# A change to a kernel

A Trainium2 kernel in Tile. Each change is traced through the code before it is run; then its result is given, and at the end why.

## The reference

~~~python
import numpy as np
import jax
import jax.numpy as jnp
def _softmax(x, axis=-1):
    return jax.nn.softmax(x, axis=axis)
def _gelu(x):
    return jax.nn.gelu(x, approximate=True)
def _silu(x):
    return jax.nn.silu(x)
def _sigmoid(x):
    return jax.nn.sigmoid(x)
def _layernorm(x, axis=-1, eps=1e-05):
    m = jnp.mean(x, axis=axis, keepdims=True)
    v = jnp.var(x, axis=axis, keepdims=True)
    return (x - m) / jnp.sqrt(v + eps)
def _scatter_add(tgt, idx, src, axis=0):
    return tgt.at[idx].add(src)
def _segment_sum(src, seg, n):
    return jax.ops.segment_sum(src, seg, n)
kernel_name = 'mk_gnn_preln_d1_gnn_r8_bad59f'
def setup_inputs(seed: int=0):
    np.random.seed(seed)
    _w = jnp.asarray
    def _rec_inputs():
        import jax
        import jax.numpy as jnp
        _gk = jax.random.key(seed)
        x = -0.0003713 + 1 * jax.random.normal(jax.random.fold_in(_gk, 1), (12500, 256), jnp.float32)
        src = jax.random.randint(jax.random.fold_in(_gk, 2), (200000,), 0, 12500, jnp.int32)
        dst = jnp.minimum((12500 * jax.random.uniform(jax.random.fold_in(_gk, 3), (200000,)) ** 2.0).astype(jnp.int32), 99999)
        _o = jnp.argsort(dst, stable=True)
        src = src[_o]
        dst = dst[_o]
        return (x, src, dst)
    x, src, dst = _rec_inputs()
    def _L0_gnn_setup():
        import jax, jax.numpy as jnp
        import numpy as np
        N, HID, HEADS = (6250, 256, 8)
        D = HID // HEADS
        E = 100000
        def _gnn_layer(x, edge_index, Wq, bq, Wk, bk, Wv, bv, Wskip, bskip, gamma, beta):
            n = x.shape[0]
            src, dst = (edge_index[0], edge_index[1])
            q = (x @ Wq + bq).reshape(n, HEADS, D)
            k = (x @ Wk + bk).reshape(n, HEADS, D)
            v = (x @ Wv + bv).reshape(n, HEADS, D)
            logits = jnp.einsum('ehd,ehd->eh', q[dst], k[src]) / jnp.sqrt(jnp.float32(D))
            seg_max = jax.ops.segment_max(logits, dst, num_segments=n)
            expv = jnp.exp(logits - seg_max[dst])
            denom = jax.ops.segment_sum(expv, dst, num_segments=n)
            attn = expv / denom[dst]
            agg = jax.ops.segment_sum(attn[:, :, None] * v[src], dst, num_segments=n)
            out = agg.reshape(n, HID) + (x @ Wskip + bskip)
            h = jax.nn.gelu(out, approximate=False)
            y = x + h
            mu = jnp.mean(y, axis=-1, keepdims=True)
            var = jnp.var(y, axis=-1, keepdims=True)
            return (y - mu) / jnp.sqrt(var + 1e-05) * gamma + beta
        key = jax.random.key(seed)
        ks = jax.random.split(key, 12)
        s = 0.02
        x = jax.random.normal(ks[0], (N, HID), dtype=jnp.float32)
        edge_index = jax.random.randint(ks[1], (2, E), 0, N, dtype=jnp.int64)
        Wq = jax.random.normal(ks[2], (HID, HID), dtype=jnp.float32) * s
        bq = jnp.zeros((HID,), dtype=jnp.float32)
        Wk = jax.random.normal(ks[3], (HID, HID), dtype=jnp.float32) * s
        bk = jnp.zeros((HID,), dtype=jnp.float32)
        Wv = jax.random.normal(ks[4], (HID, HID), dtype=jnp.float32) * s
        bv = jnp.zeros((HID,), dtype=jnp.float32)
        Wskip = jax.random.normal(ks[5], (HID, HID), dtype=jnp.float32) * s
        bskip = jnp.zeros((HID,), dtype=jnp.float32)
        gamma = jnp.ones((HID,), dtype=jnp.float32)
        beta = jnp.zeros((HID,), dtype=jnp.float32)
        return {'x': x, 'edge_index': edge_index, 'Wq': Wq, 'bq': bq, 'Wk': Wk, 'bk': bk, 'Wv': Wv, 'bv': bv, 'Wskip': Wskip, 'bskip': bskip, 'gamma': gamma, 'beta': beta}
    _L0_gnn_all = _L0_gnn_setup()
    _L0_gnn_in = {k: v for k, v in _L0_gnn_all.items() if k in ('Wq', 'bq', 'Wk', 'bk', 'Wv', 'bv', 'Wskip', 'bskip', 'gamma', 'beta')}
    del _L0_gnn_all
    return {'x': x, 'src': src, 'dst': dst, 'L0_gnn_Wq': _L0_gnn_in['Wq'], 'L0_gnn_bq': _L0_gnn_in['bq'], 'L0_gnn_Wk': _L0_gnn_in['Wk'], 'L0_gnn_bk': _L0_gnn_in['bk'], 'L0_gnn_Wv': _L0_gnn_in['Wv'], 'L0_gnn_bv': _L0_gnn_in['bv'], 'L0_gnn_Wskip': _L0_gnn_in['Wskip'], 'L0_gnn_bskip': _L0_gnn_in['bskip'], 'L0_gnn_gamma': _L0_gnn_in['gamma'], 'L0_gnn_beta': _L0_gnn_in['beta']}
def reference(x, src, dst, L0_gnn_Wq, L0_gnn_bq, L0_gnn_Wk, L0_gnn_bk, L0_gnn_Wv, L0_gnn_bv, L0_gnn_Wskip, L0_gnn_bskip, L0_gnn_gamma, L0_gnn_beta):
    import jax
    import jax.numpy as jnp
    def _L0_gnn_ref(x, edge_index, Wq, bq, Wk, bk, Wv, bv, Wskip, bskip, gamma, beta):
        import jax, jax.numpy as jnp
        import numpy as np
        N, HID, HEADS = (6250, 256, 8)
        D = HID // HEADS
        E = 100000
        def _gnn_layer(x, edge_index, Wq, bq, Wk, bk, Wv, bv, Wskip, bskip, gamma, beta):
            n = x.shape[0]
            src, dst = (edge_index[0], edge_index[1])
            q = (x @ Wq + bq).reshape(n, HEADS, D)
            k = (x @ Wk + bk).reshape(n, HEADS, D)
            v = (x @ Wv + bv).reshape(n, HEADS, D)
            logits = jnp.einsum('ehd,ehd->eh', q[dst], k[src]) / jnp.sqrt(jnp.float32(D))
            seg_max = jax.ops.segment_max(logits, dst, num_segments=n)
            expv = jnp.exp(logits - seg_max[dst])
            denom = jax.ops.segment_sum(expv, dst, num_segments=n)
            attn = expv / denom[dst]
            agg = jax.ops.segment_sum(attn[:, :, None] * v[src], dst, num_segments=n)
            out = agg.reshape(n, HID) + (x @ Wskip + bskip)
            h = jax.nn.gelu(out, approximate=False)
            y = x + h
            mu = jnp.mean(y, axis=-1, keepdims=True)
            var = jnp.var(y, axis=-1, keepdims=True)
            return (y - mu) / jnp.sqrt(var + 1e-05) * gamma + beta
        return _gnn_layer(x, edge_index, Wq, bq, Wk, bk, Wv, bv, Wskip, bskip, gamma, beta)
    edge_index = jnp.stack([src, dst])
    h = jnp.maximum(_layernorm(x, axis=-1), 0.0)
    x = x + _L0_gnn_ref(h, edge_index, L0_gnn_Wq, L0_gnn_bq, L0_gnn_Wk, L0_gnn_bk, L0_gnn_Wv, L0_gnn_bv, L0_gnn_Wskip, L0_gnn_bskip, L0_gnn_gamma, L0_gnn_beta)
    return x
~~~

## The kernel

This version passes the check below. Parts that the changes do not touch are left out, as marked.

~~~python
import math
from contextlib import ExitStack
import concourse.bass as bass
import concourse.tile as tile
from concourse import mybir
from concourse._compat import with_exitstack
from concourse.bass import ds
from concourse.masks import make_identity
F32 = mybir.dt.float32
F32R = mybir.dt.float32r
BF16 = mybir.dt.bfloat16
I32 = mybir.dt.int32
U8 = mybir.dt.uint8
AF = mybir.ActivationFunctionType
# ... lines 15 to 20 stand in the diff
P = 128
HEADS = 8
BIG = 1.0e38
OFF = 1 << 20
EPS = 1e-5
S = 8
K = 3
CH = K * P
WN = 64
# ... lines 30 to 34 left out
SURE = 50
PAD = 127.0
ROOM = 128
QT = 6
IN_RANGE = "every node's number in the tables made on the chip is clamped to the list of nodes"
@with_exitstack
def gnn_kernel(ctx: ExitStack, tc: tile.TileContext, x, src, dst, Wq, bq, Wk, bk, Wv, bv,
               Wskip, bskip, gamma, beta, out):
    nc = tc.nc
    N, HID = x.shape
    E = src.shape[0]
    D = HID // HEADS
    KC = HID // P
    SUMS = HEADS * (D + 1)
    KV = 2 * HID
    NBLK = N // P + 1
    NP = NBLK * P
    NB = next(n for n in (7, 6, 5, 4, 3, 2, 1) if NBLK % n == 0)
    assert HID % P == 0 and NP + P <= OFF and NBLK <= P and N > P
    dram = ctx.enter_context(tc.tile_pool(name="dram", bufs=1, space=DRAM))
    consts = ctx.enter_context(tc.tile_pool(name="consts", bufs=1))
# ... lines 56 to 60 left out
    w_s = consts.tile([P, KC, HID], F32, name="w_s")
# ... lines 62 to 70 left out
    def rows(t, a):
        return nc.scalar.dma_start(t, bass.AP(tensor=a.tensor, offset=a.offset,
                                              ap=[[0, t.shape[0]], [1, HID]]))
    def pieces(b3, b, scale):
        with tc.tile_pool(name="pcs", bufs=1) as pool:
            left = pool.tile([3, 3, HID], F32, name="left")
            t = pool.tile([3, 3, HID], BF16, name="piece")
            own = pool.tile([3, 2], F32, name="piece_of")
# ... lines 79 to 96 left out
    def transposed(pool, psum, h):
# ... lines 98 to 100 left out
        hT = pool.tile([P, KC, P], F32, name="hT")
# ... lines 102 to 112 left out
    def project():
        last, turned, products = None, None, []
# ... lines 115 to 121 left out
        with tc.tile_pool(name="proj_c", bufs=1) as cpool, \
                tc.tile_pool(name="proj", bufs=2) as pool, \
                tc.tile_pool(name="proj_ps", bufs=2, space=PSUM) as psum:
# ... lines 125 to 150 left out
            def prepare(g):
# ... lines 152 to 170 left out
                last = nc.vector.scalar_tensor_tensor(nr[:, :, 0], mv[:, :, 0], -1.0, nr[:, :, 1],
# ... lines 172 to 180 left out
            for g, (b0, n) in enumerate(zip(starts, sizes)):
# ... lines 182 to 199 left out
                for b in range(n):
                    hT, turned = transposed(pool, psum, h[:, b, :])
# ... lines 202 to 235 left out
    def finish(pool, psum, n, xt, sums, weights, h, b_s, bet, o):
# ... lines 237 to 242 left out
        for b in range(n):
            hT, _ = transposed(pool, psum, h[:, b, :])
# ... lines 245 to 262 left out
    NST = -(-(LEN + LEN // 128) // (CH - 1))
# ... lines 264 to 267 left out
    NT = NP + P
    NSLOT = (NBLK + S - 1) // 2 * 2
    assert NSLOT <= P
    pl = ctx.enter_context(tc.tile_pool(name="plan", bufs=1))
# ... lines 272 to 274 left out
    slot_row = pl.tile([1, NSLOT // 2, 4], I32, name="slot_row")
# ... lines 276 to 279 left out
    with tc.tile_pool(name="pln", bufs=1) as pool, tc.tile_pool(name="pln_e", bufs=1) as ep, \
            tc.tile_pool(name="pln_ps", bufs=1, space=PSUM) as psum:
# ... lines 282 to 290 left out
    with branch.Else():
# ... lines 292 to 295 left out
        with tc.tile_pool(name="gfin", bufs=2) as pool, \
                tc.tile_pool(name="gfin_c", bufs=1) as cpool, \
                tc.tile_pool(name="gfin_ps", bufs=2, space=PSUM) as psum:
# ... lines 299 to 302 left out
            for b0 in range(0, NBLK, NB):
                xt = pool.tile([P, NB, HID], F32, name="x_f")
                sums = pool.tile([P, NB, SUMS], F32, name="sums")
# ... lines 306 to 329 left out
def load_edges(nc, pool, a, E, C, fill, name):
    t = pool.tile([P, C], I32, name=name)
    full, rest = divmod(E, C)
# ... lines 333 to 346 left out
def make_plan(tc, pool, ep, psum, src, dst, N, LEN, NST, SLACK, NT, dram, ident, flag, idx, d0_row,
              slot_row, e_tab, pen_tab, products, bytes_x, bytes_row):
    nc = tc.nc
    E = src.shape[0]
    STEP = CH - 1
    C = -(-max(E, (S - 1) * LEN + SLACK + STEP * NST + 1) // P)
# ... lines 353 to 379 left out
    last = pool.tile([NST, S], F32, name="last")
# ... lines 381 to 391 left out
    step = pool.tile([NST, 1], F32, name="step")
    nc.gpsimd.iota(step, pattern=[[0, 1]], base=0, channel_multiplier=STEP,
                   allow_small_or_imprecise_dtypes=True)
# ... lines 395 to 427 left out
    turn = pool.tile([NST, S], F32, name="turn")
# ... lines 429 to 467 left out
    nc.vector.tensor_scalar(full, done, float(P), None, op0=OP.is_ge)
# ... lines 469 to 522 left out
    M = slot_row.shape[1] * 2
# ... lines 524 to 528 left out
    due = pool.tile([1, M], I32, name="due")
    nc.gpsimd.iota(due, pattern=[[1, M // 2], [0, 2]], base=0, channel_multiplier=0)
    nc.vector.tensor_scalar(due, due, FIN_RATE, None, op0=OP.mult)
    nc.vector.tensor_scalar(due, due, 5, None, op0=OP.arith_shift_right)
    late = pool.tile([1, 2, M], F32, name="late")
# ... lines 534 to 599 left out
def make_near(tc, near, near_n, late):
    nc = tc.nc
    with tc.tile_pool(name="near", bufs=1) as pool:
# ... lines 603 to 618 left out
        for out, count, first, w, twice, base in parts:
# ... lines 620 to 645 left out
            if base:
                ends = pool.tile([6 * S, 1], F32, name="near_e")
                nc.vector.tensor_sub(ends, pick[:, 3:4], pick[:, 5:6])
                nc.vector.tensor_scalar(out[:, ::w], grp[:, ::w], ends, None, op0=OP.mult)
def walk_streams(tc, N, HID, NST, KL, many, ident, idx, d0_row, slot_row, near, near_n, e_tab, pen_tab, h_tab,
                 kv_tab, q_pc, table, x, out, w_s, one_row, b_s3, b_o3, gam, eps):
    nc = tc.nc
    KV = kv_tab.shape[1]
    SUMS = HID + HEADS
    D = HID // HEADS
    SH = S * HEADS
    KC = HID // P
    NT = table.shape[1]
    NPAIR = slot_row.shape[1]
    tab = table.rearrange("s n d -> (s n) d")
    latest = {}
    def keep(ins):
        before = latest.get(ins.ins.engine)
        if before is not None:
            tc.add_manual_dep(ins.ins, before, mybir.DependencyInfo(
# ... lines 666 to 674 stand in the diff
        return a.rearrange("n d -> (n d)").bitcast(U8), 4 * d
    def at_byte(a, first, n, used):
        flat, size = a
        first = nc.s_assert_within(first, 0, flat.shape[0] - n * size,
                                   skip_runtime_bounds_check_because=IN_RANGE)
        return flat[ds(first, n * size)].rearrange("(n d) -> n d", d=size)[:, :4 * used]
    x_b, out_b, h_b, q_b, tab_b = (bytes_of(a) for a in (x, out, h_tab, q_pc, tab))
    row_b = [bytes_of(table[s]) for s in range(S)]
    BX, BR = 4 * HID, 4 * KV
    class Pair:
        own, depth = "", 2
        def __init__(self, pool, m, ps_h, ps_o, keep):
            self.pool, self.m, self.ps_h, self.ps_o, self.keep = pool, m, ps_h, ps_o, keep
        def places(self):
            self.sums = self.pool.tile([P, 2, SUMS], F32, name="sums")
# ... lines 690 to 692 left out
            self.g = self.sums.rearrange("p b d -> p (b d)")[:, :2 * HID].rearrange(
                "p (b d) -> p b d", b=2)
            self.y = self.o
        def fetch(self):
            self.places()
            rows = loaded(slot_row[0:1, self.m, 0:4], (S * NT - P) * BR)
            for b in range(2):
                self.rows_of(self.sums[:, b, :], tab_b, rows[2 + b], SUMS)
                self.rows_of(self.x[:, b, :], x_b, rows[b], HID)
                self.rows_of(self.h[:, b, :], h_b, rows[b], HID)
        def rows_of(self, t, tab, first, used):
            self.keep(nc.sync.dma_start(t.bitcast(U8), at_byte(tab, first, P, used)))
        def divisors(self):
            self.den = self.pool.tile([P, 2, HEADS], F32, name="den")
            self.keep(nc.vector.tensor_scalar(self.den, self.sums[:, :, :HEADS], 1e-30, None,
                                              op0=OP.max))
            self.keep(nc.vector.reciprocal(self.den, self.den))
        def turn(self):
            ps = self.ps_h()
            for b in range(2):
# ... lines 713 to 720 stand in the diff
                self.sums[:, :, HEADS:].rearrange("p b (h d) -> p b h d", h=HEADS),
                self.den[:, :, :, None].to_broadcast([P, 2, HEADS, D])))
        def skip(self):
            self.ps = self.ps_o()
            self.keep(nc.tensor.matmul(self.ps, one_row, b_s3, start=True, stop=False,
                                       skip_group_check=True))
            for b in range(2):
                for c in range(KC):
                    self.keep(nc.tensor.matmul(self.ps[:, b, :], self.hT[:, b, c, :], w_s[:, c, :],
                                               start=False, stop=False, skip_group_check=True))
        def add(self):
            for b in range(2):
                self.keep(nc.tensor.matmul(self.ps[:, b, :], ident, self.o[:, b, :], start=False,
                                           stop=True, skip_group_check=True))
        def gelu(self):
            self.keep(nc.scalar.activation(self.g, self.ps, AF.Gelu))
        def stats(self):
            self.keep(nc.vector.tensor_add(self.g, self.g, self.h))
            st = self.pool.tile([P, 2, 6], F32, name="st")
            self.mv = self.pool.tile([P, 2, 2], F32, name="mv" + self.own, bufs=self.depth)
            for b in range(2):
                self.keep(nc.vector.bn_stats(st[:, b, :], self.g[:, b, :]))
            for b in range(2):
                self.keep(nc.vector.bn_aggr(self.mv[:, b, :], st[:, b, :]))
        def root(self):
            self.rstd = self.pool.tile([P, 2], F32, name="rstd" + self.own, bufs=self.depth)
            self.keep(nc.scalar.activation(self.rstd, self.mv[:, :, 1], AF.Sqrt, bias=eps))
        def factors(self):
            self.nm = self.pool.tile([P, 2], F32, name="nm" + self.own, bufs=self.depth)
            self.keep(nc.vector.reciprocal(self.rstd, self.rstd))
            self.keep(nc.vector.scalar_tensor_tensor(self.nm, self.mv[:, :, 0], -1.0, self.rstd,
                                                     op0=OP.mult, op1=OP.mult))
        def normal(self):
            for b in range(2):
                self.keep(nc.scalar.activation(self.g[:, b, :], self.g[:, b, :], AF.Identity,
                                               scale=self.rstd[:, b:b + 1],
                                               bias=self.nm[:, b:b + 1]))
        def shifted(self):
            self.xb = hot_ps.tile([P, 2, HID], F32, name="ps_hot")
            self.keep(nc.tensor.matmul(self.xb, one_row, b_o3, start=True, stop=False,
                                       skip_group_check=True))
            for b in range(2):
                self.keep(nc.tensor.matmul(self.xb[:, b, :], ident, self.x[:, b, :], start=False,
                                           stop=True, skip_group_check=True))
        def scale(self):
            self.keep(nc.vector.tensor_mul(self.g, self.g,
                                           gam[:, None, :].to_broadcast([P, 2, HID])))
            self.keep(nc.vector.tensor_add(self.y, self.g, self.xb))
        def store(self, b):
            if b == 0 and not self.own:
# ... lines 771 to 781 stand in the diff
            self.x = room[:, 2 * SUMS:2 * SUMS + 2 * HID].rearrange("p (b d) -> p b d", b=2)
            self.h = room[:, 2 * SUMS + 2 * HID:2 * SUMS + 4 * HID].rearrange(
                "p (b d) -> p b d", b=2)
            self.o = self.g = self.sums[:, :, HEADS:]
            self.y = self.x
        def fetch_rows(self):
            self.places()
            rows = loaded(slot_row[0:1, self.m, 0:4], (S * NT - P) * BR)
            self.nodes, self.rows = rows[:2], rows[2:]
            for b, node in enumerate(self.nodes):
                self.rows_of(self.x[:, b, :], x_b, node, HID)
                self.rows_of(self.h[:, b, :], h_b, node, HID)
        def fetch_sums(self):
            for b, row in enumerate(self.rows):
                self.rows_of(self.sums[:, b, :], tab_b, row, SUMS)
    rest = []
    with ExitStack() as es:
        def pool_of(name, bufs, **kw):
            return es.enter_context(tc.tile_pool(name=name, bufs=bufs, **kw))
        one = pool_of("wk1", 1)
        gath = pool_of("gath", 1)
        early = pool_of("early", 3)
        hold = pool_of("hold", 2)
        hot = pool_of("hot", 2)
        work = pool_of("work", 2)
        fin = pool_of("fin", 2)
        qe_ps = pool_of("qe_ps", 2, space=PSUM)
        hot_ps = pool_of("hot_ps", 2, space=PSUM)
# ... lines 810 to 816 left out
        for i in range(2):
            t = one.tile([P, S, HEADS], F32, name=f"wden{i}")
            nc.vector.memset(t, 1.0)
            wden.append(t)
        def nodes(c):
            return loaded(d0_row[0:1, c * S:(c + 1) * S], (N - 1) * BR)
        dummy = one.tile([1, 2], F32, name="dummy")
        nc.vector.memset(dummy, 1.0)
        def table_of(function):
            keep(nc.scalar.activation(dummy[:, 1:2], dummy[:, 0:1], function))
        def tiles_of(c):
            return KL if c == NST - 1 else K
        rows = [[gath.tile([P, S, KV], F32, name=f"kv{i}{j}") for j in range(K)] for i in range(2)]
        ORDER = (1, 0, 2)
        turned = xt_ps.tile([P, CH + 2 * SH], F32, name="ps_x")
        step = [dict() for _ in range(NST + 3)]
# ... lines 833 to 863 left out
        def gather_next(c, j, part):
            if 0 <= c < NST - 2 and j < tiles_of(c + 2):
                gather(c + 2, j, range(2 * part, 2 * part + 2), latest[DVE] if part else None)
        def hot_e(c, i):
            if i == 0:
                step[c]["to_e"] = hot.tile([P, QT, CH], F32R, name="to_e")
            ps = hot_ps.tile([P, S * WN], F32, name="ps_hot")
# ... lines 871 to 874 left out
        def hot_n(c, j):
            n = near_n.shape[1]
            if j == 0:
                step[c]["to_n"] = hot.tile([P, K, n], F32, name="to_n", bufs=1)
            ps = hot_ps.tile([P, S * WN], F32, name="ps_hot")[:, :n]
            keep(nc.tensor.matmul(ps, step[c]["et"][:, j * P:(j + 1) * P], near_n, start=True,
                                  stop=True))
            keep(nc.scalar.activation(step[c]["to_n"][:, j, :], ps, AF.Relu, scale=-1.0,
                                      bias=ones))
        def spread(c, j, half):
            g = step[c]
            ps = qe_ps.tile([P, 2, 2, HID], F32, name="ps_qe")
            for a in range(2):
                for b in range(2):
                    i, at, w = rows_of(4 * half + 2 * a + b)
                    keep(nc.tensor.matmul(ps[:, b, a, :],
                                          g["to_e"][at:at + w, i, j * P:(j + 1) * P],
                                          g["qw"][at:at + w, i, :], start=True, stop=True))
            g["qe", half] = ps
        def times(c, j, half):
            g = step[c]
            k = g["kv"][j][:, 4 * half:4 * half + 4, :HID].rearrange("p (a b) d -> p a b d", a=2)
            keep(nc.vector.tensor_tensor(k, g["qe", half].rearrange("p b a d -> p a b d"), k,
                                         op=OP.mult))
        def total(c, j):
            g = step[c]
            if j == 0:
                g["L"] = work.tile([P, K, SH], F32, name="L")
            keep(nc.vector.tensor_reduce(g["L"][:, j, :].rearrange("p (s h) -> p s h", s=S),
                                         g["kv"][j][:, :, :HID].rearrange(
                                             "p s (h d) -> p s h d", h=HEADS),
                                         AX.X, OP.add))
        def turn(c, j):
            g = step[c]
            keep(nc.tensor.transpose(turned[:SH, j * P:(j + 1) * P], g["L"][:, j, :], ident))
            if j == 0:
                keep(nc.scalar.copy(turned[:SH, 0:1],
                                    low0 if c == 0 else step[c - 1]["M"][:, CH - 1:]))
        def maxima(c):
            g = step[c]
            n = tiles_of(c) * P
            X, R, pen = turned[:SH, :n], turned[SH:, :n], g["pen"]
            M = g["M"] = work.tile([SH, CH], F32, name="M")[:, :n]
            W = g["W"] = work.tile([SH, CH], F32, name="W", bufs=1)[:, :n]
            keep(nc.vector.tensor_tensor_scan(R, pen[:SH, :n], X, -BIG, op0=OP.add, op1=OP.max))
            keep(nc.vector.tensor_tensor_scan(mirrored(M, 0, n), mirrored(pen[SH:, :], 1, n),
                                              mirrored(R, 0, n), -BIG, op0=OP.add, op1=OP.max))
            keep(nc.vector.tensor_tensor(W, X, M, op=OP.subtract))
        def exponent(c):
            W = step[c]["W"]
            keep(nc.scalar.activation(W, W, AF.Exp))
# ... lines 926 to 928 left out
        def turn_back(c):
            for j in range(tiles_of(c)):
                keep(nc.tensor.transpose(weight(j).rearrange("p s h -> p (s h)"),
                                         step[c]["W"][:, j * P:(j + 1) * P], ident[:SH, :SH]))
        def carried(c):
            g = step[c]
            g["vw"] = [work.tile([P, S, SUMS], F32, name="vw", bufs=K) for _ in range(K)]
            keep(nc.scalar.copy(wden[c % 2][0:1], g["kv"][0][0:1, :, HID - HEADS:HID]))
        def weigh(c, j):
            g = step[c]
            t = g["vw"][j]
            wj = weight(j)
            keep(nc.vector.tensor_tensor(
                t[:, :, HEADS:].rearrange("p s (h d) -> p s h d", h=HEADS),
                wj[:, :, :, None].to_broadcast([P, S, HEADS, D]),
                g["kv"][j][:, :, HID:].rearrange("p s (h d) -> p s h d", h=HEADS), op=OP.mult))
            if j == 0:
# ... lines 946 to 959 stand in the diff
            ps = g["ps", i]
            for j in tiles:
                for s in streams:
# ... lines 963 to 976 stand in the diff
                for s in streams:
                    at = where(s)[1]
                    keep(nc.scalar.copy(step[c + 1]["kv"][0][0:1, s, HID - HEADS:],
                                        ps[at:at + 1, :]))
            for s in streams:
                _, at, w = where(s)
                keep(nc.sync.dma_start(at_byte(row_b[s], g["nodes"][s], USED[w], SUMS),
                                       g["sums"][at + 1:at + 1 + USED[w], i, :].bitcast(U8)))
        due = {}
        for m in range(NPAIR):
            due.setdefault(min(NST, FIN_FIRST + m * FIN_RATE // 32), []).append(m)
        assert all(len(ms) == 1 for c, ms in due.items() if c < NST)
        rest = due.get(NST - 1, []) + due.get(NST, [])
        extra = [m for m in rest if m >= SURE]
        rest = [m for m in rest if m < SURE]
# ... lines 992 to 996 left out
        for c in range(2):
            for j in range(tiles_of(c)):
# ... lines 999 to 1004 left out
        for half in range(2):
            spread(0, 0, half)
        for i in range(QT):
            hot_e(1, i)
        for j in range(K - 1):
            for half in range(2):
                times(0, j, half)
                spread(0, j + 1, half)
            total(0, j)
# ... lines 1014 to 1040 stand in the diff
                                 lambda: hot_ps.tile([P, 2, KC, P], F32, name="ps_hot"),
                                 lambda: ag_ps.tile([P, 2 * HID], F32, name="ps_a").rearrange(
                                     "p (b d) -> p b d", b=2),
                                 keep)
            if c + 2 < NST:
                windows(c + 2)
            for half in range(2):
                times(c, K - 1, half)
                gather_next(c - 1, 1, 1 + half)
                spread(c + 1, 0, half)
            if older:
                older.shifted()
            total(c, K - 1)
            gather_next(c - 1, 1, 3)
            if c:
                weigh(c - 1, K - 1)
                gather_next(c - 1, K - 1, 0)
            turn(c, K - 1)
            if older:
                older.scale()
                older.store(0)
                older.store(1)
            if pair:
                pair.fetch()
            maxima(c)
            gather_next(c - 1, K - 1, 1)
            if before:
                before.stats()
            if c:
                add_up(c - 1, 0, range(K - 1, K))
                add_up_products(c - 1, 1)
            exponent(c)
            turn_back(c)
            if c:
                add_up_results(c - 1, 1)
            if c:
                add_up(c - 1, 2)
            carried(c)
            for half in range(2):
                times(c + 1, 0, half)
                gather_next(c - 1, K - 1, 2 + half)
                spread(c + 1, 1, half)
            total(c + 1, 0)
            weigh(c, 1)
            gather_next(c, 0, 0)
            for j in range(K):
                hot_n(c, j)
            turn(c + 1, 0)
            if before:
                before.root()
            if pair:
                pair.turn()
                pair.divisors()
                pair.divide()
                pair.skip()
# ... lines 1096 to 1098 left out
            if pair:
                table_of(AF.Gelu)
                pair.add()
                pair.gelu()
            if pair or before:
                table_of(AF.Exp)
            for half in range(2):
                times(c + 1, 1, half)
                gather_next(c, 0, 1 + half)
                if tiles_of(c + 1) == K:
                    spread(c + 1, K - 1, half)
            total(c + 1, 1)
            gather_next(c, 0, 3)
            if before:
                before.factors()
            weigh(c, 0)
            gather_next(c, 1, 0)
# ... lines 1116 to 1131 stand in the diff
            add_up(c, 0, range(K - 1))
            if c + 2 < NST:
# ... lines 1134 to 1222 stand in the diff
            if i > 1:
                lasts[i - 2].scale()
                lasts[i - 2].store(0)
                lasts[i - 2].store(1)
        if extra:
            with tc.If(many > 0):
                for m in extra:
                    p = Pair(fin, m, lambda: hot_ps.tile([P, 2, KC, P], F32, name="ps_hot"),
                             lambda: ag_ps.tile([P, 2 * HID], F32, name="ps_a").rearrange(
                                 "p (b d) -> p b d", b=2), lambda ins: ins)
                    for stage in (p.fetch, p.turn, p.skip, p.divisors, p.divide, p.add, p.gelu,
                                  p.stats, p.root, p.factors, p.normal, p.shifted, p.scale):
                        stage()
                    for b in range(2):
                        p.store(b)
def walk_partitions(tc, src, dst, N, NP, HID, ident, flag, q_tab, kv_tab, table, dram):
    nc = tc.nc
    E = src.shape[0]
    KV = kv_tab.shape[1]
    D = HID // HEADS
    SUMS = HID + HEADS
    ROW = SUMS + HEADS
    T = 8
    C = -(-E // (P * T)) * T
# ... lines 1247 to 1252 left out
    edge = walk.enter_context(tc.tile_pool(name="edge", bufs=1))
    dst_i = load_edges(nc, edge, dst, E, C, N, "dst_g")
    src_i = load_edges(nc, edge, src, E, C, 0, "src_g")
    with tc.tile_pool(name="zero", bufs=1) as pool:
# ... lines 1257 to 1272 left out
    with tc.tile_pool(name="prep", bufs=1) as pool:
# ... lines 1274 to 1279 left out
        own = pool.tile([P, 1], F32, name="own")
        nc.gpsimd.iota(own, pattern=[[0, 1]], base=NP, channel_multiplier=1,
                       allow_small_or_imprecise_dtypes=True)
# ... lines 1283 to 1285 left out
        nc.vector.scalar_tensor_tensor(d, first, own, d, op0=OP.mult, op1=OP.add)
# ... lines 1287 to 1293 left out
    gath = walk.enter_context(tc.tile_pool(name="gath", bufs=3))
    acc = walk.enter_context(tc.tile_pool(name="acc", bufs=4))
    small = walk.enter_context(tc.tile_pool(name="small", bufs=3))
    loaded = {}
# ... lines 1298 to 1306 left out
        loaded[c] = (qt, kvt)
# ... lines 1308 to 1311 left out
    for c in range(NCHUNK):
# ... lines 1313 to 1324 left out
        nc.scalar.activation(
            pen[:, :SC].rearrange("p (h t) -> p h t", h=HEADS)[:, :, 1:],
            same[:, None, c * T:(c + 1) * T].to_broadcast([P, HEADS, T]), AF.Copy,
            scale=BIG, bias=-BIG)
        R = small.tile([P, HEADS, T + 1], F32, name="R")
        M = small.tile([P, HEADS, T + 1], F32, name="M")
# ... lines 1331 to 1364 left out
    with tc.tile_pool(name="mrg", bufs=1) as pool, \
            tc.tile_pool(name="mrg_ps", bufs=1, space=PSUM) as psum:
# ... lines 1367 to 1405 left out
        step = pool.tile([P, P], F32, name="step")
        nc.gpsimd.iota(step, pattern=[[-1, P]], base=0, channel_multiplier=1,
                       allow_small_or_imprecise_dtypes=True)
# ... lines 1409 to 1411 left out
        before = pool.tile([P, 2, P], F32, name="before")
# ... lines 1413 to 1432 left out
def sort_edges(tc, src_i, dst_i, sorted_d, ident, nblk):
    nc = tc.nc
    C = dst_i.shape[1]
    with tc.tile_pool(name="srt", bufs=1) as one, tc.tile_pool(name="srt2", bufs=2) as two, \
            tc.tile_pool(name="srt_ps", bufs=1, space=PSUM) as psum:
# ... lines 1438 to 1440 left out
        step = one.tile([P, P], F32, name="s_step")
        nc.gpsimd.iota(step, pattern=[[1, P]], base=0, channel_multiplier=-1,
                       allow_small_or_imprecise_dtypes=True)
        above = one.tile([P, P], F32, name="above")
        below = one.tile([P, P], F32, name="below")
        nc.vector.tensor_scalar(above, step, 0.0, None, op0=OP.is_gt)
        nc.vector.tensor_scalar(below, step, 0.0, None, op0=OP.is_lt)
# ... lines 1448 to 1484 left out
        with tc.For_i(0, C, 1) as i:
# ... lines 1486 to 1505 left out
            pair = two.tile([P, 2], I32, name="pair")
# ... lines 1507 to 1517 left out
def kernel(**inputs):
# ... lines 1519 to 1525 left out
    for name in _INS:
        a = _np.ascontiguousarray(inputs[name])
        arrays[f"in_{name}_dram"] = a
        args.append(nc.dram_tensor(f"in_{name}_dram", a.shape, _mybir.dt.from_np(a.dtype),
                                   kind="ExternalInput").ap())
    args.append(nc.dram_tensor("out_0_dram", inputs['x'].shape, _mybir.dt.float32,
# ... lines 1532 to 1536 left out
~~~

## The check

Each version is built for the chip and then run in the instruction-level simulator with its race detector on. The run must end, and the outputs must be finite and agree with the reference within bounds. A version can fail by a data race, a semaphore race, a deadlock, NaN or inf, wrong values, a read of memory that it has not written, or a refusal by the build. The simulator fills memory that was never written with NaN and refuses most reads of bytes that still belong to an earlier tile. Tile gives a tile its slot at its first write; tiles of one tag take their slots in the order in which the code first writes them, while other ready work may be reordered; a deadlock over slots is found when the kernel is built.

## Change 1, to the kernel above

~~~diff
--- before.py
+++ after.py
@@ -15,6 +15,7 @@
 OP = mybir.AluOpType
 AX = mybir.AxisListType
 SP = mybir.EngineType.SP
+POOL = mybir.EngineType.Pool
 DVE = mybir.EngineType.DVE
 PSUM = bass.MemoryType.PSUM
 DRAM = bass.MemoryType.DRAM
@@ -666,9 +667,9 @@
                 mybir.DependencyClass.NoSync, mybir.DependencyReason.DATA), reason="kept order")
         latest[ins.ins.engine] = ins.ins.name
         return ins
-    def loaded(a, most):
+    def loaded(a, most, engine=SP):
         return nc.values_load_multi_w_load_instructions(
-            a, engines=[SP], min_val=0, max_val=most,
+            a, engines=[engine], min_val=0, max_val=most,
             skip_runtime_bounds_check_because=IN_RANGE)[1]
     def bytes_of(a):
         n, d = a.shape
@@ -713,8 +714,10 @@
                 for c in range(KC):
                     self.keep(nc.tensor.transpose(ps[:, b, c, :], self.h[:, b, c * P:(c + 1) * P],
                                                   ident))
-            self.hT = self.pool.tile([P, 2, KC, P], F32, name="hT", bufs=1)
+            self.hT = self.turned_h()
             self.keep(nc.scalar.copy(self.hT, ps))
+        def turned_h(self):
+            return self.pool.tile([P, 2, KC, P], F32, name="hT", bufs=1)
         def divide(self):
             self.keep(nc.vector.tensor_mul(
                 self.o.rearrange("p b (h d) -> p b h d", h=HEADS),
@@ -771,11 +774,20 @@
                 self.nodes = loaded(slot_row[0:1, self.m, 0:2], (N - P) * BX)
             self.keep(nc.sync.dma_start(at_byte(out_b, self.nodes[b], P, HID),
                                         self.y[:, b, :].bitcast(U8)))
+        def store_aside(self):
+            nodes = loaded(slot_row[0:1, self.m, 0:2], (N - P) * BX, POOL)
+            for b in range(2):
+                self.keep(nc.gpsimd.dma_start(at_byte(out_b, nodes[b], P, HID),
+                                              self.y[:, b, :].bitcast(U8)))
     class Last(Pair):
-        own, depth = "_l", 4
-        def __init__(self, pool, m, room, ps_h, ps_o, keep):
+        own, depth = "_l", 5
+        def __init__(self, pool, m, room, early, ps_h, ps_o, keep):
             Pair.__init__(self, pool, m, ps_h, ps_o, keep)
-            self.room = room
+            self.room, self.early = room, early
+        def turned_h(self):
+            if not self.early:
+                return Pair.turned_h(self)
+            return self.room[:, :2 * KC * P].rearrange("p (b k d) -> p b k d", b=2, k=KC)
         def places(self):
             room = self.room
             self.sums = room[:, :2 * SUMS].rearrange("p (b d) -> p b d", b=2)
@@ -946,14 +958,16 @@
                 keep(nc.vector.tensor_tensor(t[:, :, :HEADS], wj, wden[c % 2], op=OP.mult))
             else:
                 keep(nc.vector.tensor_copy(t[:, :, :HEADS], wj))
+        def turns(c):
+            return range(K) if c < NST - 2 else (1, 0, 2)[:tiles_of(c)]
         def add_up(c, i, tiles=range(K)):
             add_up_products(c, i, tiles)
-            if tiles[-1] == tiles_of(c) - 1:
+            if tiles[-1] == turns(c)[-1]:
                 add_up_results(c, i)
         def add_up_products(c, i, tiles=range(K)):
             g = step[c]
             streams = [s for s in range(S) if where(s)[0] == i]
-            if tiles[0] == 0:
+            if tiles[0] == turns(c)[0]:
                 g["ps", i] = (hot_ps.tile([P, 2 * HID], F32, name="ps_hot")
                               if i == 1 or i == 2 and c > NST - 3 else
                               ag_ps.tile([P, 2 * HID], F32, name="ps_a"))[:, :SUMS]
@@ -963,14 +977,16 @@
                     _, at, w = where(s)
                     keep(nc.tensor.matmul(ps[at:at + w, :],
                                           g["to_n"][:, j, i * P + at:i * P + at + w],
-                                          g["vw"][j][:, s, :], start=j == 0,
-                                          stop=j == tiles_of(c) - 1, skip_group_check=True))
+                                          g["vw"][j][:, s, :], start=j == turns(c)[0],
+                                          stop=j == turns(c)[-1], skip_group_check=True))
         def add_up_results(c, i):
             g = step[c]
             streams = [s for s in range(S) if where(s)[0] == i]
             ps = g["ps", i]
             if i == 0:
-                g["sums"] = work.tile([P, 3, SUMS], F32, name="sums_w", bufs=1)
+                g["sums"] = (work.tile([P, 3, SUMS], F32, name="sums_w", bufs=1) if c < NST - 1
+                             else half_of(step[c - 1]["kv"][0], 1)[:, :3 * SUMS].rearrange(
+                                 "p (i d) -> p i d", i=3))
                 g["nodes"] = nodes(c)
             keep(nc.scalar.copy(g["sums"][:, i, :], ps))
             if c + 1 < NST:
@@ -1014,27 +1030,11 @@
             if j == 0:
                 nc.vector.memset(step[0]["kv"][0][0:1, :, HID - HEADS:], 0.0)
             turn(0, j)
-        assert len(rest) <= 4
-        lasts, banks = [], {}
-        def room(i):
-            if i % 2 == 0:
-                room.tile = rows[NST % 2][i // 2].rearrange("p s d -> p (s d)")
+        def half_of(t, i):
             half = S * KV // 2
-            return room.tile[:, i % 2 * half:i % 2 * half + half]
-        def bank(i):
-            def get():
-                if i % 2 == 0:
-                    banks[i // 2] = qe_ps.tile([P, 2, 2, HID], F32, name="ps_qe")
-                return banks[i // 2][:, i % 2]
-            return get
-        def last(i):
-            if i < len(rest):
-                lasts.append(Last(fin, rest[i], room(i),
-                                  lambda: hot_ps.tile([P, 2, KC, P], F32, name="ps_hot"),
-                                  bank(i), keep))
-                lasts[i].fetch_rows()
+            return t.rearrange("p s d -> p (s d)")[:, i * half:i * half + half]
         pair = before = older = None
-        for c in range(NST - 1):
+        for c in range(NST - 2):
             pair_next = None
             if c in due:
                 pair_next = Pair(fin, due[c][0],
@@ -1116,16 +1116,6 @@
             turn(c + 1, 1)
             if before:
                 before.normal()
-            if c == NST - 2:
-                if before:
-                    before.shifted()
-                    before.scale()
-                    before.store(0)
-                    before.store(1)
-                if pair_next:
-                    pair_next.fetch()
-                for i in range(4):
-                    last(i)
             if c + 2 < NST:
                 for i in range(QT // 2, QT):
                     hot_e(c + 2, i)
@@ -1134,89 +1124,142 @@
                 penalties(c + 2)
             if c + 3 < NST:
                 prefetch(c + 3)
-            if c == NST - 2:
-                weigh(c, K - 1)
-                add_up(c, 0, range(K - 1, K))
-                add_up(c, 1)
-                if pair_next:
-                    pair_next.turn()
-                    pair_next.skip()
-            if c == NST - 2:
-                add_up(c, 2)
-            older, before, pair = before if c < NST - 2 else None, pair, pair_next
+            older, before, pair = before, pair, pair_next
             if c > 1:
                 step[c - 2] = None
-        c = NST - 1
-        for j in range(tiles_of(c)):
-            if tiles_of(c) == K and j < 2:
-                times(c, K - 1, j)
-            hot_n(c, j)
-            if tiles_of(c) == K and j == 1:
-                total(c, K - 1)
-        if tiles_of(c) == K:
-            turn(c, K - 1)
-        maxima(c)
-        exponent(c)
-        if before:
-            before.stats()
-        if pair:
-            pair.divisors()
-            pair.divide()
-        turn_back(c)
-        carried(c)
-        if before:
-            before.root()
-        weigh(c, 0)
-        if before:
-            before.factors()
-        if pair:
-            table_of(AF.Gelu)
-            pair.add()
-            pair.gelu()
-        if before:
-            before.normal()
-            before.shifted()
-        for p in lasts[:1]:
-            p.turn()
-        for j in range(1, tiles_of(c) - 1):
-            weigh(c, j)
+        a, b = NST - 2, NST - 1
+        assert tiles_of(b) == 2 and a in due and len(rest) == 4 and older and before and pair
+        banks = []
+        def bank():
+            if not banks:
+                t = qe_ps.tile([P, 2, 2, HID], F32, name="ps_qe")
+                banks.extend((t[:, 1], t[:, 0]))
+            return banks.pop()
+        def last(m, t, i, early):
+            return Last(fin, m, half_of(t, i), early,
+                        lambda: hot_ps.tile([P, 2, KC, P], F32, name="ps_hot"), bank, keep)
+        kv = step[a]["kv"]
+        spare = rows[b % 2][K - 1]
+        late = last(due[a][0], spare, 0, False)
+        lasts = [last(rest[0], spare, 1, True), last(rest[1], kv[1], 0, True),
+                 last(rest[2], kv[1], 1, False), last(rest[3], kv[0], 0, False)]
+        pair.ps_o = bank
+        older.shifted()
+        for half in range(2):
+            times(a, K - 1, half)
+            gather_next(a - 1, 1, 1 + half)
+            spread(b, 0, half)
+        total(a, K - 1)
+        gather_next(a - 1, 1, 3)
+        weigh(a - 1, K - 1)
+        turn(a, K - 1)
+        older.scale()
+        older.store(0)
+        older.store(1)
+        pair.fetch()
+        maxima(a)
+        add_up(a - 1, 0, range(K - 1, K))
+        add_up_products(a - 1, 1)
+        exponent(a)
+        turn_back(a)
+        add_up_results(a - 1, 1)
+        add_up(a - 1, 2)
+        late.fetch_rows()
+        lasts[0].fetch_rows()
+        carried(a)
+        for half in range(2):
+            times(b, 0, half)
+            spread(b, 1, half)
+        total(b, 0)
+        weigh(a, 1)
+        for j in range(K):
+            hot_n(a, j)
+        turn(b, 0)
+        add_up_products(a, 0, (1,))
+        pair.turn()
+        late.fetch_sums()
+        lasts[1].fetch_rows()
+        lasts[2].fetch_rows()
+        for half in range(2):
+            times(b, 1, half)
+        total(b, 1)
+        pair.skip()
+        turn(b, 1)
+        weigh(a, 0)
+        lasts[3].fetch_rows()
+        late.turn()
+        late.skip()
+        weigh(a, 2)
+        maxima(b)
+        add_up_products(a, 0, (0,))
+        add_up_products(a, 1, (1, 0))
+        exponent(b)
+        before.stats()
+        add_up(a, 0, (2,))
+        add_up_products(a, 2, (1, 0))
+        turn_back(b)
+        add_up(a, 1, (2,))
+        add_up(a, 2, (2,))
+        carried(b)
+        for j in range(2):
+            hot_n(b, j)
+        lasts[0].turn()
+        lasts[0].skip()
+        weigh(b, 1)
+        pair.divisors()
+        pair.divide()
+        pair.add()
         for i in range(3):
-            add_up(c, i, range(tiles_of(c) - 1))
-        weigh(c, tiles_of(c) - 1)
+            add_up_products(b, i, (1,))
+        table_of(AF.Gelu)
+        pair.gelu()
+        weigh(b, 0)
         for i in range(3):
-            add_up(c, i, range(tiles_of(c) - 1, tiles_of(c)))
-        for p in lasts[:1]:
-            p.skip()
-        if before:
-            before.scale()
+            add_up(b, i, (0,))
         for p in lasts:
             p.fetch_sums()
-        if pair:
-            pair.stats()
-            pair.root()
-            pair.factors()
-            pair.normal()
-            pair.shifted()
-            pair.scale()
-            table_of(AF.Gelu)
-        for p in lasts[1:]:
-            p.turn()
-            p.skip()
-        for p in (before, pair):
-            if p:
-                p.store(0)
-                p.store(1)
-        for p in lasts:
-            p.divisors()
-            p.divide()
-            p.add()
+        late.divisors()
+        late.divide()
+        late.add()
+        late.gelu()
+        pair.stats()
+        lasts[1].turn()
+        lasts[1].skip()
+        late.stats()
+        table_of(AF.Sqrt)
+        ends = (before, pair, late)
+        for p in ends:
+            p.root()
+        for p in ends:
+            p.factors()
+        for p in ends:
+            p.normal()
+        lasts[2].turn()
+        lasts[2].skip()
+        for i, p in enumerate(ends):
+            p.shifted()
+            p.scale()
+            p.store_aside()
+            if i == 0:
+                lasts[3].turn()
+                lasts[3].skip()
+            elif i == 1:
+                lasts[0].divisors()
+                lasts[0].divide()
+                lasts[0].add()
+        table_of(AF.Gelu)
+        for i, p in enumerate(lasts):
+            if i:
+                p.divisors()
+                p.divide()
+                p.add()
             p.gelu()
         table_of(AF.Sqrt)
-        for i in range(len(lasts) + 2):
-            if i < len(lasts):
+        for i in range(6):
+            if i < 4:
                 lasts[i].stats()
                 lasts[i].root()
-            if 0 < i <= len(lasts):
+            if 0 < i <= 4:
                 lasts[i - 1].factors()
                 lasts[i - 1].normal()
                 lasts[i - 1].shifted()
~~~

### Trace

1. Hunks in diff order.
 - `POOL` name; `loaded` gains `engine=SP`.
 - `turn` obtains `self.hT` through `turned_h()` (pool `fin`, tag `hT`, bufs=1).
 - New `store_aside`: registers on Pool, stores issued from `nc.gpsimd`.
 - `Last`: depth 5, new `early`; when early, hT is `room[:, :2 * KC * P]`.
 - `turns(c)`: tile order (1, 0, 2) for the last two steps; it sets the PSUM open, start, stop and result points.
 - `g["sums"]` of step NST-1 lies in half 1 of `step[c-1]["kv"][0]`.
 - `room`, `bank` and `last` are replaced by `half_of`; the loop stops at NST-3.
 - Steps a = NST-2 and b = NST-1 are written out by hand, with `late`, four `lasts` and a new `bank()` over `qe_ps`.

2. Room sizes. HID=256, HEADS=8, so SUMS=264 and KV=512. A half of a kv tile is 8·512/2 = 2048 floats. A `Last` uses 2·264 + 4·256 = 1552 of them. The borrowed sums of step b use 3·264 = 792. All fit.

3. Are the rooms free when filled?
 - `spare = rows[b % 2][K - 1]`: with `tiles_of(b) == 2`, `gather_next(c, 2, ...)` is skipped for step b. Its last reader, `weigh(a - 1, K - 1)`, stands before `late.fetch_rows()`.
 - `kv[1]` is last read by `weigh(a, 1)`, before `lasts[1].fetch_rows()`.
 - `kv[0]` is last read by `weigh(a, 0)`, before `lasts[3].fetch_rows()`. `carried(a)` is earlier still, and half 1 is first written by `add_up_results(b, 0)`.
 - `step[a]` is not None: the loop clears at most step NST-5.

4. Gathers of step b. The loop trip c = NST-3 issues all four parts of j=0 and part 0 of j=1. The tail adds parts 1, 2 and 3 of j=1 with `a - 1 = NST-3 < NST-2`. Complete on the printed calls; the body of `gather` is left out.

5. Accumulation flags. For a, `turns` is (1, 0, 2): group 0 gets (1,), (0,), then `add_up(a, 0, (2,))`; groups 1 and 2 get (1, 0) and (2,). Start falls on j=1 and stop on j=2. For b it is (1, 0): the first call starts, `add_up(b, i, (0,))` stops and evacuates. Step a-1 = NST-3 uses `range(K)`, so 2 closes it. `hot_n` runs for every j before its products. The carry into `step[b]["kv"][0]` is written by the `add_up` calls of a, before `carried(b)` and `weigh(b, 0)`. In order.

6. Could PSUM slots lock?
 - `bank()` pops `t[:, 0]`, then `t[:, 1]`. Tile T1 serves `pair` and `late`; T2 serves `lasts[0]` and `lasts[1]`; T3 serves `lasts[2]` and `lasts[3]`. Each half is 512 fp32, one bank, so two `start=True` groups do not share a bank.
 - T1 is first written at `pair.skip()`, after both `times(b, 1, half)` have read their spread tiles. T3 needs T1 released, and `pair.gelu()` and `late.gelu()` precede `lasts[2].skip()`.
 - `hot_ps` has two slots. Groups 1 and 2 of a hold both from `add_up_products(a, 2, (1, 0))` until their results; only `turn_back(b)` lies between among possible users, and it writes `weight(j)`. Groups 1 and 2 of b hold both until `add_up(b, i, (0,))`, with no other hot tile between; `pair.add()` goes into T1. No cycle seen.

7. Single-slot tiles. `W`: `maxima(b)` follows `turn_back(a)`. `to_n`: `hot_n(b, 0)` follows `add_up(a, 2, (2,))`. `hT` in `fin`: `pair.skip()` precedes `late.turn()`, whose skip precedes the later non-early users. `mv_l`, `rstd_l` and `nm_l` have depth 5 for five `Last` objects. These close.

8. `store_aside` loads the node numbers on Pool and issues a plain copy from SBUF to DRAM there. The Trainium skill lists plain DMAs from GpSimd as SWDGE, and no transpose is involved. `late.y` is its `x` area, written by `scale` before the store. Legal on the printed lines.

9. Early hT. `room[:, :2 * KC * P]` is columns 0 to 511. `self.sums = room[:, :2 * SUMS]` is columns 0 to 527. Question: is every early `turn`/`skip` finished before the same object's `fetch_sums`? The constructor gives early=True to `lasts[0]` (`last(rest[0], spare, 1, True)`) and to `lasts[1]` (`last(rest[1], kv[1], 0, True)`).
 - `lasts[0].turn()` and `lasts[0].skip()` stand before `weigh(b, 1)`, ahead of `for p in lasts: p.fetch_sums()`. Safe.
 - `lasts[1]`: the loop fetches its sums first; after `late.gelu()` and `pair.stats()` comes `lasts[1].turn()`, whose `nc.scalar.copy(self.hT, ps)` writes columns 0 to 511 of the same room. No later `fetch_sums` restores them.
 So the aggregated sums of `rest[1]` are overwritten. Tile orders the DMA write before the copy by the tile's access history, so this is no race; the loss is certain on every schedule.

10. Values that follow. `lasts[1].divisors()` reads `sums[:, :, :HEADS]`: columns 0..7 and 264..271, now transposed h. By the reference, h is `jnp.maximum(layernorm, 0)`, so about half its entries are exactly 0. `max(0, 1e-30)` gives 1e-30, and its reciprocal 1e30. `divide` multiplies 32 columns of h values around 1 by 1e30, giving about 1e30, finite. `add` puts this into PSUM, and `gelu` of a positive 1e30 stays about 1e30.

11. Then `stats`: `bn_stats` forms squared deviations of about 1e60, above the fp32 limit 3.4e38, so the variance field becomes inf (or NaN if a difference of infinities is taken). With eight divisors per row about half zero, nearly every partition is hit. If the variance is inf, `root` gives inf, `factors` gives 0 and `normal` gives 0, so the stored rows could be finite yet wrong. The non-finite value nevertheless appears on the way first.

12. Remaining objects. `lasts[2]` and `lasts[3]` have early=False, so `Pair.turned_h` gives them a separate tile and their late turns are harmless. `late` likewise.

13. Weighing. The one certain fault is the hT of `lasts[1]` landing on its already fetched sums. It raises no build, race or slot objection, and shows first as an overflow to inf in the statistics. Wrong finite rows are the alternative if only final outputs are looked at. Forecast: failure by inf or NaN on the way, wrong values second.

Verdict before the run: it produces NaN or inf (chance of passing: 4 in 100).

### Result

The version produced NaN or inf.

~~~text
NonfiniteError: st_23035 has 256 nonfinite elements, 33.33333333333333%
~~~

## Trying a fix

Steps 9 to 11 found this fault. Tile `st_23035` is the `st` of `stats`; 256 is likely two variance fields on 128 partitions of one six-field `bn_stats` write, 33.33 percent. The `True` given to `lasts[1]` must become `False`, since its turn follows its fetched sums.

~~~diff
--- before.py
+++ after.py
@@ -1142,5 +1142,5 @@
         spare = rows[b % 2][K - 1]
         late = last(due[a][0], spare, 0, False)
-        lasts = [last(rest[0], spare, 1, True), last(rest[1], kv[1], 0, True),
+        lasts = [last(rest[0], spare, 1, True), last(rest[1], kv[1], 0, False),
                  last(rest[2], kv[1], 1, False), last(rest[3], kv[0], 0, False)]
         pair.ps_o = bank
~~~

With `False`, `lasts[1].turn()` copies into the separate `hT` tile, so the sums fetched into its room survive until `divisors` and `divide`. The single `hT` slot gains one user between `late` and `lasts[2]`, but each `turn` is followed by its `skip` before the next user, so no wait cycle arises and no space is added. The remaining risk is a fault hidden by the early stop, in the banks or the stores on Pool; passing is likely. Chance of passing: 88 in 100.

The patched version passed the check.

The pass confirms that the non-finite value came from the early placement in `lasts[1]`; the patched version was not run on a chip. The patch cures the fault. It gives up the borrowed room for that object, whose copy now waits for the single `hT` slot. "must become `False`" is too strong: fetching the sums of `lasts[1]` after its `skip`, or moving its `turn` and `skip` to just ahead of the loop, would by the printed code also serve; neither was run.

## Why change 1 failed

A borrowed area may hold scratch only while it holds no data that is still to be read: the scratch must be done before the data is fetched, or begin after the data's last read. The rule applies here because `turned_h` and `places` both cut their views from column 0 of `self.room`. Before the change every `Last` took `hT` from its own tile in `fin`, so the later `turn` calls could follow `fetch_sums`. The code settles that a chip would lose the same sums, since the overwrite follows the written order; not run.

The trace in hindsight. Step 9 decided it, by setting the columns of hT against those of the sums and the place of `lasts[1].turn()` after the `fetch_sums` loop. The first run bears out step 11 in that a non-finite value appears in the statistics; it stopped there, so it leaves open whether the stored rows would have been finite. The pass of the patched version bears out step 12 on the objects without early. Step 10 took the content of h from the reference, since the lines that write the h table are left out; step 4 rested on the unseen body of `gather`.

To carry over. When a change lets scratch data share a buffer with data fetched later, check for each object given the flag that the scratch is written and read before that object's fetch, or only after the fetched data has been read for the last time, not just for the first object.
